# A change to a kernel

A Trainium2 kernel in raw Bass. Each change is traced through the code before it is run; then its result is given, and at the end why.

## The inputs

From the reference program:

~~~python
kernel_name = 'mk_hybrid_d1_jaxref_r8_cb97f6'
~~~

The reference program's inputs, by name, type and shape:

~~~text
L0_attn_a_x: float32 [8, 512, 128]
L0_attn_a_wq: float32 [128, 128]
L0_attn_a_bq: float32 [128]
L0_attn_a_wk: float32 [128, 128]
L0_attn_a_bk: float32 [128]
L0_attn_a_wv: float32 [128, 128]
L0_attn_a_bv: float32 [128]
L0_attn_a_wp: float32 [128, 128]
L0_attn_a_bp: float32 [128]
L0_attn_b_W_attn: float32 [128, 384]
L0_attn_b_b_attn: float32 [384]
L0_attn_b_W_proj: float32 [128, 128]
L0_attn_b_b_proj: float32 [128]
L0_ffn_Wq: float32 [128, 512]
L0_ffn_Wk: float32 [128, 512]
L0_ffn_Ws: float32 [128, 40]
L0_ffn_Wd: float32 [128, 40]
L0_ffn_Wv: float32 [5, 128, 64]
L0_ffn_Wo: float32 [5, 64, 128]
~~~

## The kernel

This version passes the check below. Parts that the changes do not touch are left out, as marked.

~~~python
import numpy as np
import concourse.bass as bass
from concourse import mybir
from contextlib import ExitStack
def attention_and_mixture(nc, x, wa, wp, ba, bv, bp, tab, wqk, wgv, wo, ident_in, mask_in, out):
    F32, F32R, BF = mybir.dt.float32, mybir.dt.float32r, mybir.dt.bfloat16
    ALU, ACT, AX = mybir.AluOpType, mybir.ActivationFunctionType, mybir.AxisListType
    B, T, C = x.shape
    P = 128
    NT = T // P
    ROUNDS = wa.shape[0]
    UNITS = ROUNDS * B
    LAST = UNITS + 3
    EPS = 1e-5
    HA, DA = 16, C // 16
    GA = 4
    SA = HA // GA
    SCALE_A = float(1.0 / np.sqrt(np.float32(DA)))
    SPLITS_Q = (0, 1, 0, 1, 2, 0)
    SPLITS_K = (0, 0, 1, 1, 0, 2)
    NSP = len(SPLITS_Q)
    ROWS_P1 = 96
    ROWS_P2 = ROWS_P1 + 2
    HF, DF, E = 8, 64, wo.shape[0] // 64
# ... lines 25 to 27 left out
    PAIRS = HF // 2
    NG = 2 * HF * E
    NX = E * DF
    ZCH = [(0, 128), (128, 256), (256, NX)]
# ... lines 32 to 43 left out
    with ctx:
# ... lines 45 to 48 left out
        class Signal:
            def __init__(self, name, per, unit=1, times=UNITS):
                self.sem = ctx.enter_context(nc.semaphore(name))
                self.per, self.unit, self.times = per, unit, times
                self.first = per * unit
            def at(self, j, n, lag=0):
                value = j * self.first + ((1 - lag) * self.per + n) * self.unit
                return min(max(value, 0), (self.times + 1) * self.first)
# ... lines 57 to 65 left out
        xl = sb("xl", [P, NT, C])
        xr = sb("xr", [P, NT, C])
        xn = sb("xn", [P, NT, C])
        xnT = sb("xnT", [C, T])
# ... lines 70 to 74 left out
        parts = sb("parts", [P, 2, 3, T], BF)
        Qs = sb("Qs", [ROWS_P2, HA, T], BF)
        Ks = sb("Ks", [ROWS_P2, HA, T], BF)
        Vs = sb("Vs", [P, NT, HA, DA + 1])
# ... lines 79 to 87 left out
        wqk_s = sb("wqk_s", [P, 2 * HF * DF])
        wgv_s = sb("wgv_s", [P, NG + NX])
        wo_s = sb("wo_s", [P, 3, C])
        Qf = sb("Qf", [P, PAIRS, T])
        Kf = sb("Kf", [P, PAIRS, T])
        Pq = sb("Pq", [P, 2, GF * NT, T])
        gate = sb("gate", [P, E, NT, 2 * HF])
        xv = sb("xv", [P, NT, NX])
# ... lines 96 to 112 left out
        ZT = parts[:, :, :, :].rearrange("p q c t -> p (q c t)").bitcast(F32).rearrange("p (c t) -> p c t", c=3)
        S1 = [pb("S1a"), pb("S1b"), pb("S1c")]
# ... lines 115 to 117 left out
        M0_USES = ["rows1",
                   "rows2", "ZT1", "F out",
                   "rows3", "A xnT", "A qp",
                   "A kp",
                   "A yNT", "F xnT", "F gate1", "F gate3", "F k0", "F k1",
                   "rows0", "F k2", "F k3"]
        M1_USES = ["YT6",
# ... lines 125 to 129 left out
                   "YT4", "F gate0", "F gate2", "F q0", "F q1",
                   "YT5", "F q2", "F q3"]
        N_BANKS = [NA_B] * SA + [NF_B] * SF
        NS = SA + SF
        STEPS = NA_B
        F_STEPS = [(6, 8), (6, 9), (7, 6), (7, 8)]
        V_STEPS = [(s, b) for s, bs in ((1, (8, 9)), (2, (1, 3, 5, 8)), (3, (0, 2, 4, 7)), (4, (0, 1, 3, 4, 5, 6, 7)),
                                        (5, (0, 1, 2)))
                   for b in bs]
        N1 = sum(N_BANKS)
        AHEAD = 2
        BEFORE2 = [sum(N_BANKS[:s]) for s in range(NS)]
        BEFORE1 = [sum(N_BANKS[i % NS] for i in range(AHEAD, AHEAD + s)) for s in range(NS)]
        m0_filled = Signal("m0_filled", len(M0_USES), times=LAST)
        m0_drained = Signal("m0_drained", len(M0_USES), times=LAST)
        m1_filled = Signal("m1_filled", len(M1_USES), times=LAST)
        m1_drained = Signal("m1_drained", len(M1_USES), times=LAST)
        s1_filled = Signal("s1_filled", N1, times=LAST)
        s1_read = Signal("s1_read", SA * NA_B, times=LAST)
        s2_filled = Signal("s2_filled", N1, times=LAST)
# ... lines 150 to 160 stand in the diff
        resA_stored = Signal("resA_stored", 1, 16)
        resF_stored = Signal("resF_stored", 1, 16)
        wa_loaded = Signal("wa_loaded", 4, 16)
        scattered = Signal("scattered", 2 * NSP, 16)
        rowsA_in = Signal("rowsA_in", 2 * SA, 16)
        maxF_ready = Signal("maxF_ready", SF * NF_B)
        expF_done = Signal("expF_done", SF * NF_B)
        resA_ready = Signal("resA_ready", 1)
        resF_ready = Signal("resF_ready", 1)
        varA_ready = Signal("varA_ready", 1)
        varF_ready = Signal("varF_ready", 1)
        rstdA_ready = Signal("rstdA_ready", 1)
        rstdF_ready = Signal("rstdF_ready", 1)
        xnA_ready = Signal("xnA_ready", 1)
        xnF_ready = Signal("xnF_ready", 1)
        rot_ready = Signal("rot_ready", 2)
        part0_ready = Signal("part0_ready", 2)
        rest1_ready = Signal("rest1_ready", 2)
        part1_ready = Signal("part1_ready", 2)
        part2_ready = Signal("part2_ready", 2)
# ... lines 181 to 200 left out
        def place(k, use):
            uses = M0_USES if use in M0_USES else M1_USES
            if k == UNITS + 1:
                late = [u for u in uses if u in ("ZT0", "ZT1", "ZT2", "F out")]
# ... lines 205 to 216 left out
            return signal.sem, signal.at(k, place(k, use))
        def steps_of_output(k):
            return ((3, 9), (4, 1)) if k == UNITS + 1 else ((1, 9), (2, 1))
        def s1_free(k, n):
            if n <= 0:
                return (s1_read.sem, s1_read.at(k, n, 0))
            slot = max(i for i in range(NS) if BEFORE1[i] < n)
            group, b = (slot + AHEAD) % NS, n - BEFORE1[slot]
            if group >= SA:
                return expF_done.sem, expF_done.at(k, (group - SA) * NF_B + b, 2)
            done = sum(N_BANKS[(i + AHEAD) % NS] for i in range(slot) if (i + AHEAD) % NS < SA) + b
            return s1_read.sem, s1_read.at(k, done)
        def parts_of(j):
            return dict(a=0 <= j - 1 < UNITS, f=0 <= j - 2 < UNITS, f_end=0 <= j - 3 < UNITS, a_prep=0 <= j < UNITS,
                        f_prep=0 <= j - 1 < UNITS)
        block = ctx.enter_context(nc.Block())
        @block.sync
        def _(sp):
# ... lines 235 to 252 stand in the diff
                    for i in range(2):
                        sp.dma_start(Qs[ROWS_P1 + i:ROWS_P1 + i + 1, GA * group:GA * group + GA, :],
                                     mrowA[i * GA * NT:(i + 1) * GA * NT, :]).then_inc(rowsA_in.sem, 16)
                if f_end:
                    sp.wait_ge(resA_ready.sem, resA_ready.at(j, 1, 2))
                    sp.dma_start(xr[:, :, :], stream(j - 3)).then_inc(xrF_loaded.sem, 16)
                if a:
                    rows(1)
# ... lines 261 to 271 stand in the diff
                    sp.wait_ge(resF_ready.sem, resF_ready.at(j, 1, 3))
                    sp.dma_start(stream(j - 3), res[:, :, :]).then_inc(resF_stored.sem, 16)
# ... lines 274 to 286 stand in the diff
                                         parts[:, qk, order[r], :]).then_inc(scattered.sem, 16)
                if a:
                    sp.wait_ge(resA_ready.sem, resA_ready.at(j, 1, 1))
                    sp.dma_start(stream(j - 1), res[:, :, :]).then_inc(resA_stored.sem, 16)
                if a_prep:
                    rows(0)
            for j in range(LAST):
                iteration(j, **parts_of(j))
            sp.wait_ge(resF_stored.sem, resF_stored.at(UNITS - 1, 1))
        @block.tensor
        def _(pe):
            for s in (m0_filled, m1_filled, s1_filled, s2_filled, y_filled):
                pe.sem_inc(s.sem, s.first)
            pe.wait_ge(consts_loaded.sem, 16 * NSET)
            pe.wait_ge(dve_init.sem, dve_init.per)
            pe.wait_ge(consts_cast.sem, consts_cast.per)
            def iteration(j, a, f, f_end, a_prep, f_prep):
                def skip(use):
                    pe.wait_ge(*free_for(j, use))
                    pe.sem_inc(is_full(use), 1)
                    pe.sem_inc(is_free(use), 1)
                def pass1(slot, b):
                    group, n = (slot + AHEAD) % NS, BEFORE1[slot] + b + 1
                    t = S1[(n - 1) % len(S1)]
                    if group >= SA and b % GF:
                        return
                    if not (a if slot < 2 else f if slot < 6 else a_prep):
                        if b == 0:
                            pe.wait_ge(*s1_free(j, n - 1))
                            pe.sem_inc(s1_filled.sem, N_BANKS[group])
                            if group < SA:
                                pe.sem_inc(s1_read.sem, N_BANKS[group])
                        return
                    if group == 0 and b == 0:
                        pe.wait_ge(scattered.sem, scattered.at(j, 2 * NSP))
# ... lines 322 to 328 stand in the diff
                            nc.tensor.matmul(t[:, col:col + keys], Qs[0:ROWS_P1, hh, qt * P:keys],
                                             Ks[0:ROWS_P1, hh, 0:keys], start=True, stop=False)
                            last = nc.tensor.matmul(t[:, col + qt * P:col + keys], identb[:, :], maskb[:, :],
                                                    start=False, stop=True)
                        last.then_inc(s1_filled.sem, 1)
                    else:
# ... lines 335 to 340 stand in the diff
                    n = BEFORE2[slot] + b + 1
                    t = S2[(n - 1) % len(S2)]
                    if not (a if slot < SA else f):
                        if b == 0:
                            pe.wait_ge(exps_done.sem, exps_done.at(j, n - 1))
# ... lines 346 to 351 stand in the diff
                    if slot < SA:
                        for h, kt, col in BANKS_A2[b]:
                            hh = GA * slot + h
                            last = nc.tensor.matmul(t[:, col:col + T - kt * P], Ks[0:ROWS_P2, hh, kt * P:kt * P + P],
                                                    Qs[0:ROWS_P2, hh, kt * P:T], start=True, stop=True)
                    else:
                        pe.wait_ge(expF_done.sem, expF_done.at(j, NF_B * (slot - SA) + b + 1, 2))
                        for kt in range(NT):
                            last = nc.tensor.transpose(t[:, kt * P:kt * P + P], Pq[:, slot % 2, b, kt * P:kt * P + P],
                                                       ident[:, :])
                    last.then_inc(s2_filled.sem, 1)
                def has_values(slot):
                    return f_end if slot == 0 else a if slot <= SA else f
                def values(slot, kt):
                    group = (slot - 1) % NS
                    if not has_values(slot):
                        if kt == 0:
                            pe.wait_ge(y_copied.sem, y_copied.at(j, slot))
                            pe.sem_inc(y_filled.sem, 1)
# ... lines 371 to 374 left out
                    if group < SA:
# ... lines 376 to 380 left out
                        for h in range(GA):
                            b, col = next((b, c) for b in range(NA_B) for hh, t, c in BANKS_A2[b] if (hh, t) == (h, kt))
                            last = nc.tensor.matmul(Y[32 * h:32 * h + DA + 1, kt * P:T], Vs[:, kt, GA * group + h, :],
                                                    PT[:, group % 2, b, col:col + T - kt * P],
                                                    start=(kt == 0), stop=(kt == NT - 1), tile_position=(0, 32 * h))
                    else:
                        if kt == 0:
                            pe.wait_ge(exps_done.sem, exps_done.at(j, BEFORE2[slot]))
# ... lines 389 to 396 left out
                def rows(group):
                    use = f"rows{group}"
                    if not (a_prep if group == 0 else a):
# ... lines 400 to 406 left out
                def value_transposes(slot):
                    use = f"YT{(slot - 2) % NS}"
                    if not (f_end if slot < 2 else a if slot < 2 + SA else f):
                        return skip(use)
                    pe.wait_ge(y_copied.sem, y_copied.at(j, slot))
                    pe.wait_ge(*free_for(j, use))
                    t = bank(use)
                    for i in range(NT):
                        last = nc.tensor.transpose(t[:, i * P:(i + 1) * P], ySB[:, i * P:(i + 1) * P], ident[:, :])
                    last.then_inc(is_full(use), 1)
                def xn_transposes(use, has):
                    if not has:
                        return skip(use)
                    if use == "A xnT":
                        pe.wait_ge(xnA_ready.sem, xnA_ready.at(j, 1))
                    else:
                        pe.wait_ge(xnF_ready.sem, xnF_ready.at(j, 1, 1))
                    pe.wait_ge(*free_for(j, use))
                    t = bank(use)
                    for i in range(NT):
                        last = nc.tensor.transpose(t[:, i * P:(i + 1) * P], xn[:, i, :], ident[:, :])
                    last.then_inc(is_full(use), 1)
                def a_project(use):
                    if not a_prep:
                        return skip(use)
                    if use == "A q":
                        pe.wait_ge(wa_loaded.sem, wa_loaded.at(j, 4))
                        pe.wait_ge(*drained(j, "A xnT"))
# ... lines 435 to 437 left out
                    nc.tensor.matmul(t[:, :], wa_s[:, w, :], xnT[:, :], start=True, stop=True).then_inc(is_full(use), 1)
                def a_project_values():
                    if not a_prep:
# ... lines 441 to 443 left out
                    for i in range(NT):
                        last = nc.tensor.matmul(t[:, i * C:(i + 1) * C], xnT[:, i * P:(i + 1) * P], wa_s[:, 4, :],
# ... lines 446 to 456 left out
                def a_output():
                    if not a:
                        return skip("A out")
                    pe.wait_ge(xrA_loaded.sem, xrA_loaded.at(j, 3, 1))
                    pe.wait_ge(*drained(j, "A yNT"))
                    pe.wait_ge(*free_for(j, "A out"))
                    t = bank("A out")
                    for i in range(NT):
                        last = nc.tensor.matmul(t[:, i * C:(i + 1) * C], yT[:, i * P:(i + 1) * P], wp_s[:, :],
                                                start=True, stop=True)
                    last.then_inc(is_full("A out"), 1)
                def f_project(p):
                    for i, use in enumerate((f"F q{p}", f"F k{p}")):
                        if not f_prep:
                            skip(use)
                            continue
                        pe.wait_ge(*free_for(j, use))
                        t = bank(use)
                        w0 = i * HF * DF + p * P
                        nc.tensor.matmul(t[:, :], wqk_s[:, w0:w0 + P], xnT[:, :], start=True,
                                         stop=True).then_inc(is_full(use), 1)
                def f_gates(i):
                    use = f"F gate{i}"
                    if not f_prep:
# ... lines 481 to 486 stand in the diff
                                     start=True, stop=True).then_inc(is_full(use), 1)
                def z_transposes(c):
                    use = f"ZT{c}"
                    if not f_end:
                        return skip(use)
                    if c == 0:
                        pe.wait_ge(z_acc.sem, z_acc.at(j, HF - 1, 3))
                    lo, hi = ZCH[c]
                    pe.wait_ge(*free_for(j, use))
                    t = bank(use)
                    for i in range(NT):
                        zi = Z[:, i, :, :].rearrange("p e d -> p (e d)")
                        last = nc.tensor.transpose(t[0:hi - lo, i * P:(i + 1) * P], zi[:, lo:hi], ident[:, :])
                    last.then_inc(is_full(use), 1)
                def f_output():
                    if not f_end:
                        return skip("F out")
                    pe.wait_ge(*drained(j, "ZT2"))
                    pe.wait_ge(*drained(j, "ZT1"))
                    pe.wait_ge(*free_for(j, "F out"))
                    t = bank("F out")
                    for i in range(NT):
                        for c, (lo, hi) in enumerate(ZCH):
                            last = nc.tensor.matmul(t[:, i * C:(i + 1) * C], ZT[0:hi - lo, c, i * P:(i + 1) * P],
                                                    wo_s[0:hi - lo, c, :], start=(c == 0), stop=(c == 2))
# ... lines 512 to 517 stand in the diff
                        if b < N_BANKS[slot]:
                            pass2(slot, b)
# ... lines 520 to 526 stand in the diff
                        if at == (2, 6):
                            a_project("A q")
                        if at == (2, 7):
                            a_project("A qp")
                        if at == (3, 4):
                            a_project("A k")
                            a_project("A kp")
                        if at == (5, 3):
                            a_project_values()
                        if at == (5, 2):
# ... lines 537 to 553 stand in the diff
                            z_transposes(1)
                            z_transposes(2)
                        if at == out_step:
                            f_output()
            for j in range(LAST):
                iteration(j, **parts_of(j))
        @block.scalar
        def _(act):
            for s in (exps_done, expF_done, y_copied, part0_ready, part1_ready, sig_e):
                act.sem_inc(s.sem, s.first)
            act.wait_ge(consts_loaded.sem, 16 * NSET)
            nc.scalar.activation(identb[:, :], ident[:, :], ACT.Copy).then_inc(consts_cast.sem, 1)
            nc.scalar.activation(maskb[:, :], maskf, ACT.Copy).then_inc(consts_cast.sem, 1)
            def iteration(j, a, f, f_end, a_prep, f_prep):
                def drain(use, dst, src):
                    act.wait_ge(*filled(j, use))
                    nc.scalar.activation(dst, src, ACT.Copy).then_inc(is_free(use), 1)
                def exps(slot, b):
                    n = BEFORE2[slot] + b + 1
                    if b == 0:
                        act.wait_ge(y_filled.sem, y_filled.at(j, slot))
                    act.wait_ge(s2_filled.sem, s2_filled.at(j, n))
# ... lines 576 to 584 left out
                def exps_f(slot, b):
# ... lines 586 to 590 left out
                    nc.scalar.activation(Pq[:, g % 2, b, :], S1[(n - 1) % len(S1)][:, :], ACT.Exp,
                                         bias=nmaxF[:, GF * g + h, qt:qt + 1],
                                         accum_out=denF[:, qt, GF * g + h:GF * g + h + 1]).then_inc(expF_done.sem, 1)
                def rows(group):
                    if not (a_prep if group == 0 else a):
                        return
                    act.wait_ge(rowsA_in.sem, rowsA_in.at(j, 2 * group, 1 if group else 0))
                    drain(f"rows{group}", mrowA[:, :], bank(f"rows{group}")[:, :].bitcast(BF)[0:2 * GA * NT, 0:P])
                def part0(qk):
                    act.wait_ge(rot_ready.sem, rot_ready.at(j, qk + 1))
                    if qk == 0:
                        act.wait_ge(scattered.sem, scattered.at(j, 0))
                    nc.scalar.activation(parts[:, qk, 0, :], rot, ACT.Copy).then_inc(part0_ready.sem, 1)
                def part1(qk):
                    act.wait_ge(rest1_ready.sem, rest1_ready.at(j, qk + 1))
                    nc.scalar.activation(parts[:, qk, 1, :], rot2, ACT.Copy).then_inc(part1_ready.sem, 1)
                def f_copies(p):
                    act.wait_ge(expF_done.sem, expF_done.at(j, NF_B * (p + 1), 2))
                    act.wait_ge(*filled(j, f"F q{p}"))
                    nc.scalar.activation(Qf[:, p, :], bank(f"F q{p}")[:, :], ACT.Copy,
                                         scale=SCALE_F).then_inc(is_free(f"F q{p}"), 1)
                    drain(f"F k{p}", Kf[:, p, :], bank(f"F k{p}")[:, :])
                def f_gates(i):
                    use = f"F gate{i}"
                    if i == 0:
                        act.wait_ge(v_mult.sem, v_mult.at(j, v_mult.per, 2))
                    act.wait_ge(*filled(j, use))
                    nc.scalar.activation(gate[:, :, i, :], bank(use)[:, 0:NG].rearrange("p (e g) -> p e g", e=E), ACT.Copy)
                    nc.scalar.activation(xv[:, i, :], bank(use)[:, NG:NG + NX], ACT.Copy).then_inc(is_free(use), 1)
                z_step, out_step = steps_of_output(j)
                for slot in range(NS):
                    for b in range(STEPS):
                        if 2 <= slot < 6 and 1 <= b <= NF_B and f:
                            exps_f(slot, b - 1)
                        if b < N_BANKS[slot] and (a if slot < SA else f):
                            exps(slot, b)
                        at = (slot, b)
                        if b == 8 and (f_end if slot == 0 else a if slot <= SA else f):
                            act.wait_ge(y_filled.sem, y_filled.at(j, slot + 1))
                            nc.scalar.activation(ySB[:, :], Y[:, :], ACT.Copy).then_inc(y_copied.sem, 1)
                        if at == (5, 2) and a:
                            drain("A yNT", yT[:, :], bank("A yNT")[:, :])
                        if b == 3 and (slot + 1) % NS < SA:
                            rows((slot + 1) % NS)
                        if at == (2, 5) and a_prep:
                            act.wait_ge(*filled(j, "A v", 1))
                            act.wait_ge(*filled(j, "F k3", 1))
                            drain("A xnT", xnT[:, :], bank("A xnT")[:, :])
                        if at in ((2, 9), (3, 9)) and a_prep:
# ... lines 640 to 645 stand in the diff
                        if at in F_STEPS and f_prep:
                            f_copies(F_STEPS.index(at))
                        if at == (6, 5) and f_prep:
                            f_gates(0)
                            f_gates(1)
                        if at == (6, 6) and f_prep:
                            f_gates(2)
                            f_gates(3)
                        if at == z_step and f_end:
                            for c in range(3):
                                lo, hi = ZCH[c]
                                if c == 0:
                                    act.wait_ge(scattered.sem, scattered.at(j, 0))
                                drain(f"ZT{c}", ZT[0:hi - lo, c, :], bank(f"ZT{c}")[0:hi - lo, :])
                        if at == (6, 7) and f_prep:
                            act.wait_ge(*drained(j, "F gate2"))
                            act.wait_ge(*drained(j, "F gate3"))
                            nc.scalar.activation(wv_s[:, :, :, :].rearrange("p e t h -> p (e t) h"),
                                                 gate[:, :, :, 0:HF].rearrange("p e t h -> p (e t) h"),
                                                 ACT.Exp, scale=-1.0).then_inc(sig_e.sem, 1)
            for j in range(LAST):
                iteration(j, **parts_of(j))
        @block.vector
        def _(dve):
            for s in (m0_drained, m1_drained, s1_read, maxF_ready, resA_ready, resF_ready, varA_ready, varF_ready, xnA_ready,
# ... lines 671 to 683 stand in the diff
                    for i in range(NT):
                        last = nc.vector.bn_stats(stats[:, i, :], src[:, i, :])
                    last.then_inc(chain.sem, 1)
                    dve.wait_ge(chain.sem, chain.at(j, 1, lag))
                    for i in range(NT):
                        last = nc.vector.bn_aggr(mv[:, i, :], stats[:, i, :])
                    last.then_inc(chain.sem, 1)
                    dve.wait_ge(chain.sem, chain.at(j, 2, lag))
                    nc.vector.tensor_scalar(var_eps[:, :], mv[:, :, 1], EPS, None, ALU.add).then_inc(var_ready.sem, 1)
                def normalise(src, rstd_ready, xn_ready, lag):
                    dve.wait_ge(rstd_ready.sem, rstd_ready.at(j, 1, lag))
                    for i in range(NT):
                        last = nc.vector.tensor_scalar(xn[:, i, :], src[:, i, :], mv[:, i, 0:1], rstd[:, i:i + 1],
                                                       ALU.subtract, ALU.mult)
                    last.then_inc(xn_ready.sem, 1)
                def rotate(qk, half):
                    use = (("A q", "A qp"), ("A k", "A kp"))[qk][half]
                    if qk == 0 and half == 0:
                        dve.wait_ge(wa_loaded.sem, wa_loaded.at(j, 4))
                    if qk and half == 0:
                        dve.wait_ge(part2_ready.sem, part2_ready.at(j, 1))
                    dve.wait_ge(*filled(j, use))
                    nc.vector.scalar_tensor_tensor((rot, rot2)[half], bank(use)[:, :],
                                                   ba_s[:, 2 * qk + half:2 * qk + half + 1], tab_s[:, half, :],
                                                   ALU.add, ALU.mult).then_inc(is_free(use), 1)
                    if half:
                        for use in (("A q", "A qp"), ("A k", "A kp"))[qk]:
                            dve.wait_ge(*drained(j, use))
                        nc.vector.tensor_tensor(rot, rot, rot2, ALU.add).then_inc(rot_ready.sem, 1)
                def a_values():
                    dve.wait_ge(y_filled.sem, y_filled.at(j, SA + 1))
                    dve.wait_ge(*filled(j, "A v"))
                    nc.vector.tensor_tensor(
                        Vs[:, :, :, 0:DA], bank("A v")[:, :].rearrange("p (t h d) -> p t h d", t=NT, h=HA),
                        bv_s[:, :].rearrange("p (h d) -> p h d", h=HA).unsqueeze(1).broadcast_to([P, NT, HA, DA]),
                        ALU.add).then_inc(is_free("A v"), 1)
                def maxima(slot, b):
                    group, n = (slot + AHEAD) % NS, BEFORE1[slot] + b + 1
                    dve.wait_ge(s1_filled.sem, s1_filled.at(j, n))
                    t = S1[(n - 1) % len(S1)]
# ... lines 724 to 739 left out
                def split_maxima(group, lag):
# ... lines 741 to 746 left out
                    dve.wait_ge(*filled(j, f"rows{before}", 1 if group == 1 else 0))
# ... lines 748 to 751 left out
                def a_norm(g):
                    dve.wait_ge(*filled(j, f"YT{g}"))
                    v = bank(f"YT{g}")[:, :].rearrange("p (t h r) -> p t h r", t=NT, h=GA)
                    nc.vector.reciprocal(recA[:, :, :], v[:, :, :, DA]).then_inc(normA_chain.sem, 1)
                    dve.wait_ge(normA_chain.sem, normA_chain.at(j, g + 1, 1))
                    nc.vector.tensor_tensor(
                        yN[:, :, GA * DA * g:GA * DA * (g + 1)].rearrange("p t (h d) -> p t h d", h=GA), v[:, :, :, 0:DA],
                        recA[:, :, :].unsqueeze(3).broadcast_to([P, NT, GA, DA]),
# ... lines 760 to 767 left out
                def f_compare(e):
                    if e == 0:
                        dve.wait_ge(*drained(j, "F gate2"))
                        dve.wait_ge(*drained(j, "F gate3"))
# ... lines 772 to 815 left out
                def f_mix_weights():
                    dve.wait_ge(expF_done.sem, expF_done.at(j, expF_done.per, 2))
# ... lines 818 to 824 left out
                def f_mix(g, h, lag):
# ... lines 826 to 831 left out
                    if hh == 1:
                        dve.wait_ge(v_acc.sem, v_acc.at(j, v_acc.per, lag))
                    if hh > 2:
                        dve.wait_ge(z_acc.sem, z_acc.at(j, hh - 2, lag))
                    nc.vector.tensor_tensor(ztmp[:, hh % 2, :, :, :] if hh else Z[:, :, :, :],
                                            y[:, :, h:h + 1, :].broadcast_to([P, NT, E, DF]),
                                            wz[:, :, :, hh].rearrange("p e t -> p t e").unsqueeze(3).broadcast_to([P, NT, E, DF]),
                                            ALU.mult).then_inc(z_mult.sem, 1)
                    if h == GF - 1:
                        dve.wait_ge(z_mult.sem, z_mult.at(j, GF * g + GF, lag))
                        dve.sem_inc(is_free(f"YT{SA + g}"), 1)
                def f_output():
                    dve.wait_ge(xrF_loaded.sem, xrF_loaded.at(j, 1, 3))
                    dve.wait_ge(resA_stored.sem, resA_stored.at(j, 1, 2))
                    dve.wait_ge(*filled(j, "F out"))
                    nc.vector.tensor_tensor(res[:, :, :].rearrange("p t c -> p (t c)"), bank("F out")[:, :],
                                            xr[:, :, :].rearrange("p t c -> p (t c)"), ALU.add).then_inc(resF_ready.sem, 1)
                    dve.wait_ge(resF_ready.sem, resF_ready.at(j, 1, 3))
                    dve.sem_inc(is_free("F out"), 1)
                z_step, out_step = steps_of_output(j)
                for slot in range(NS):
# ... lines 853 to 858 stand in the diff
                        at = (slot, b)
                        if b in (1, 3) and slot in (0, 1, 6, 7) and (f if slot > 1 else f_end):
                            if (slot, b) == (6, 1):
                                f_mix_weights()
                            f_mix((slot - 2) % NS - SA, b // 2, 3 if slot < 2 else 2)
                        if at == (1, 6) and a_prep:
                            dve.wait_ge(xlA_loaded.sem, xlA_loaded.at(j, 1))
                            variances(xl, lnA_chain, varA_ready, 0)
                        if at in ((2, 6), (2, 7), (3, 5), (3, 6)) and a_prep:
                            rotate(*divmod(((2, 6), (2, 7), (3, 5), (3, 6)).index(at), 2))
                        if at == (1, 9) and a_prep:
                            normalise(xl, rstdA_ready, xnA_ready, 0)
                        if at == (5, 9) and f_prep:
                            normalise(res, rstdF_ready, xnF_ready, 1)
                        if at == (5, 3) and a_prep:
                            a_values()
                        if at == (5, 5) and a:
                            a_output()
                        if at in ((6, 7), (6, 8)) and f_prep:
                            for e in ((0, 1), (2, 3, 4))[b - 7]:
                                f_compare(e)
                        if at in ((6, 9), (7, 0)) and f_prep:
                            f_count(slot - 6)
                        if at in ((7, 1), (7, 2), (7, 9)) and f_prep:
                            f_sigmoid((1, 2, 9).index(b))
                        if at in V_STEPS and f:
                            f_value_product(*divmod(V_STEPS.index(at), E))
                        if at == out_step and f_end:
                            f_output()
                        if at == (5, 7) and f_prep:
                            variances(res, lnF_chain, varF_ready, 1)
                        if b == 0 and 2 <= slot < 2 + SA and a:
                            a_norm(slot - 2)
            for j in range(LAST):
                iteration(j, **parts_of(j))
        @block.gpsimd
        def _(pool):
            for s in (rstdA_ready, rstdF_ready, outA_chain, rest1_ready, part2_ready, masked, v_acc, z_acc):
                pool.sem_inc(s.sem, s.first)
            pool.wait_ge(dve_init.sem, dve_init.per)
            def iteration(j, a, f, f_end, a_prep, f_prep):
                def mask(slot, b):
                    pool.wait_ge(exps_done.sem, exps_done.at(j, BEFORE2[slot] + b + 1))
                    tiles = PT[:, slot % 2, b, :].rearrange("p (k c) -> p k c", c=P)
                    if len(BANKS_A2[b]) == 2:
                        v, pattern = tiles[:, 0::BANKS_A2[b][1][2] // P, :], [[0, 2], [1, P]]
                    else:
                        v, pattern = tiles[:, 0, :], [[1, P]]
                    last = nc.gpsimd.affine_select(out=v, in_=v, compare_op=ALU.is_ge, fill=0.0, base=0,
                                                   pattern=pattern, channel_multiplier=-1)
                    last.then_inc(masked.sem, 1)
                def deviations(var_ready, rstd_ready, lag):
                    pool.wait_ge(var_ready.sem, var_ready.at(j, 1, lag))
                    nc.gpsimd.tensor_tensor(rstd[:, :], var_eps[:, :], minus_half[:, :], ALU.pow).then_inc(rstd_ready.sem, 1)
                def rest1(qk):
                    pool.wait_ge(part0_ready.sem, part0_ready.at(j, qk + 1))
                    nc.gpsimd.tensor_tensor(rot2, rot, parts[:, qk, 0, :], ALU.subtract).then_inc(rest1_ready.sem, 1)
                def part2(qk):
                    pool.wait_ge(part1_ready.sem, part1_ready.at(j, qk + 1))
                    nc.gpsimd.tensor_tensor(parts[:, qk, 2, :], rot2, parts[:, qk, 1, :],
                                            ALU.subtract).then_inc(part2_ready.sem, 1)
# ... lines 920 to 937 left out
                for slot in range(NS):
                    for b in range(STEPS):
# ... lines 940 to 942 left out
                        if at == (1, 6) and a_prep:
                            deviations(varA_ready, rstdA_ready, 0)
                        if at in ((2, 9), (3, 9)) and a_prep:
                            rest1(slot - 2)
                        if at in ((3, 3), (4, 3)) and a_prep:
                            part2(slot - 3)
                        if at == (4, 8) and a:
                            pool.wait_ge(xrA_loaded.sem, xrA_loaded.at(j, 3, 1))
                            pool.wait_ge(resF_stored.sem, resF_stored.at(j, 1, 3))
                            nc.gpsimd.tensor_tensor(res[:, :, :], xr[:, :, :],
# ... lines 953 to 956 left out
                        if at == (5, 7) and f_prep:
# ... lines 958 to 962 left out
def kernel(L0_attn_a_x, L0_attn_a_wq, L0_attn_a_bq, L0_attn_a_wk, L0_attn_a_bk, L0_attn_a_wv, L0_attn_a_bv, L0_attn_a_wp,
# ... lines 964 to 968 left out
    B, T, C = x.shape
# ... lines 970 to 991 left out
    E, _, DH = Wv.shape
    HE = L0_ffn_Ws.shape[1]
    gates = np.concatenate([np.asarray(w).reshape(C, HE // E, E) for w in (L0_ffn_Ws, L0_ffn_Wd)], 1)
    arrays = {
# ... lines 996 to 1002 left out
        "wqk": np.concatenate([np.asarray(L0_ffn_Wq), np.asarray(L0_ffn_Wk)], 1),
        "wgv": np.concatenate([gates.transpose(0, 2, 1).reshape(C, 2 * HE), Wv.transpose(1, 0, 2).reshape(C, E * DH)], 1),
        "wo": Wo.reshape(E * DH, C),
# ... lines 1006 to 1012 left out
    args.append(nc.dram_tensor("out_x", (B, T, C), mybir.dt.float32, kind="ExternalOutput").ap())
# ... lines 1014 to 1016 left out
~~~

## The check

Each version is built for the chip and then run in the instruction-level simulator with its race detector on. The run must end, and the outputs must be finite and agree with the reference within bounds. A version can fail by a data race, a semaphore race, a deadlock, NaN or inf, wrong values, a read of memory that it has not written, or a refusal by the build. The simulator fills memory that was never written with NaN and refuses most reads of bytes that still belong to an earlier tile. The race detector takes semaphore waits and drains, with what follows from them, as order. Queue order serves between TensorE's matmuls and transposes, except in the row-tile case below; on another engine it does not order a compute instruction's write after an earlier compute instruction's read, whatever the distance. It also counts as data races, when nothing orders them, two engines on one PSUM bank and 32-partition quadrant, reads included; two matmuls from different row tiles of one tiling mode into one bank and quadrant; and two Pool instructions in which different Q7 cores both read or both write the same 16 partitions, the cores being counted from each operand's start partition. A wait on an engine's compute instruction covers its earlier compute instructions. Most reads of SBUF or PSUM bytes last written under another tensor's name are refused, padding included.

## Change 1, to the kernel above

~~~diff
--- before.py
+++ after.py
@@ -150,11 +150,12 @@
         exps_done = Signal("exps_done", N1, times=LAST)
         y_filled = Signal("y_filled", NS, times=LAST)
         y_copied = Signal("y_copied", NS, times=LAST)
-        NSET = 6
+        NSET = 2
         consts_loaded = Signal("consts_loaded", NSET, 16)
-        x_copied = Signal("x_copied", B, 16)
+        weights_loaded = Signal("weights_loaded", 4, 16)
+        ones_ready = Signal("ones_ready", 1)
         consts_cast = Signal("consts_cast", 2)
-        dve_init = Signal("dve_init", 6)
+        dve_init = Signal("dve_init", 3)
         xlA_loaded = Signal("xlA_loaded", 1, 16)
         xrA_loaded = Signal("xrA_loaded", 3, 16)
         xrF_loaded = Signal("xrF_loaded", 1, 16)
@@ -235,18 +236,12 @@
             for s in (xlA_loaded, xrA_loaded, xrF_loaded, resA_stored, resF_stored, wa_loaded, scattered,
                       rowsA_in):
                 sp.sem_inc(s.sem, s.first)
-            for b in range(B):
-                sp.dma_start(out[b], x[b]).then_inc(x_copied.sem, 16)
             sp.dma_start(ident[:, :], ident_in).then_inc(consts_loaded.sem, 16)
             sp.dma_start(maskf, mask_in).then_inc(consts_loaded.sem, 16)
-            sp.dma_start(wqk_s[:, :], wqk).then_inc(consts_loaded.sem, 16)
-            sp.dma_start(wgv_s[:, :], wgv).then_inc(consts_loaded.sem, 16)
-            sp.dma_start(wo_s[:, 0:2, :], wo[0:256, :].rearrange("(c p) n -> p c n", p=P)).then_inc(consts_loaded.sem, 16)
-            sp.dma_start(wo_s[0:NX - 256, 2, :], wo[256:NX, :]).then_inc(consts_loaded.sem, 16)
-            sp.wait_ge(x_copied.sem, 16 * B)
-            sp.wait_ge(dve_init.sem, dve_init.per)
             def stream(u):
                 return out[u % B].rearrange("(t p) c -> p t c", p=P)
+            def stream_in(u):
+                return (x if u < B else out)[u % B].rearrange("(t p) c -> p t c", p=P)
             def iteration(j, a, f, f_end, a_prep, f_prep):
                 def rows(group):
                     sp.wait_ge(*drained(j, f"rows{group}"))
@@ -261,11 +256,16 @@
                 if a_prep:
                     sp.wait_ge(xnA_ready.sem, xnA_ready.at(j, 1, 1))
                     sp.wait_ge(resF_stored.sem, resF_stored.at(j, 1, 4))
-                    sp.dma_start(xl[:, :, :], stream(j)).then_inc(xlA_loaded.sem, 16)
+                    sp.dma_start(xl[:, :, :], stream_in(j)).then_inc(xlA_loaded.sem, 16)
                     sp.wait_ge(*drained(j, "A v", 1))
                     for dst, src in ((wa_s, wa), (ba_s, ba), (bv_s, bv), (tab_s, tab)):
                         dst = dst[:, :] if len(dst.shape) == 2 else dst[:, :, :]
                         sp.dma_start(dst, src[j // B]).then_inc(wa_loaded.sem, 16)
+                if j == 0:
+                    sp.dma_start(wqk_s[:, :], wqk).then_inc(weights_loaded.sem, 16)
+                    sp.dma_start(wgv_s[:, :], wgv).then_inc(weights_loaded.sem, 16)
+                    sp.dma_start(wo_s[:, 0:2, :], wo[0:256, :].rearrange("(c p) n -> p c n", p=P)).then_inc(weights_loaded.sem, 16)
+                    sp.dma_start(wo_s[0:NX - 256, 2, :], wo[256:NX, :]).then_inc(weights_loaded.sem, 16)
                 if a:
                     rows(2)
                 if f_end:
@@ -274,13 +274,13 @@
                 if a:
                     sp.wait_ge(resF_ready.sem, resF_ready.at(j, 1, 3))
                     sp.wait_ge(resA_ready.sem, resA_ready.at(j, 1, 2))
-                    sp.dma_start(xr[:, :, :], stream(j - 1)).then_inc(xrA_loaded.sem, 16)
+                    sp.dma_start(xr[:, :, :], stream_in(j - 1)).then_inc(xrA_loaded.sem, 16)
                     sp.dma_start(wp_s[:, :], wp[(j - 1) // B]).then_inc(xrA_loaded.sem, 16)
                     sp.dma_start(bp_s[:, :], bp[(j - 1) // B]).then_inc(xrA_loaded.sem, 16)
                     rows(3)
                 if a_prep:
                     sp.wait_ge(s2_filled.sem, s2_filled.at(j, BEFORE2[SA]))
-                    for qk, (dst, order) in enumerate(((Qs, SPLITS_Q), (Ks, SPLITS_K))):
+                    for qk, (dst, order) in enumerate(((Qs, SPLITS_Q), (Ks, SPLITS_K))[:1 if j < 2 else 2]):
                         sp.wait_ge(part2_ready.sem, part2_ready.at(j, qk + 1))
                         for r in range(NSP):
                             sp.dma_start(dst[DA * r:DA * r + DA, :, :],
@@ -322,7 +322,8 @@
                     if group == SA and b == 0:
                         pe.wait_ge(*drained(j, "F q3", 1))
                         pe.wait_ge(*drained(j, "F k3", 1))
-                    pe.wait_ge(*s1_free(j, (n if group < SA else n + 1) - len(S1)))
+                    alone = group >= SA and j == UNITS + 1
+                    pe.wait_ge(*s1_free(j, (n if group < SA or alone else n + 1) - len(S1)))
                     if group < SA:
                         for h, qt, col in BANKS_A1[b]:
                             hh, keys = GA * group + h, (qt + 1) * P
@@ -335,6 +336,8 @@
                         pair, qt = group - SA, b // GF
                         for h in range(GF):
                             own = slice(DF * h, DF * h + DF)
+                            if alone and h:
+                                pe.wait_ge(*s1_free(j, n + h - len(S1)))
                             nc.tensor.matmul(S1[(n - 1 + h) % len(S1)][:, :], Qf[own, pair, qt * P:qt * P + P],
                                              Kf[own, pair, :], start=True, stop=True).then_inc(s1_filled.sem, 1)
                 def pass2(slot, b):
@@ -346,6 +349,8 @@
                             pe.sem_inc(s2_filled.sem, N_BANKS[slot])
                             pe.sem_inc(exps_done.sem, N_BANKS[slot])
                         return
+                    if b == 0 and slot == 0:
+                        pe.wait_ge(ones_ready.sem, 1)
                     if b == 0 and slot < SA:
                         pe.wait_ge(rowsA_in.sem, rowsA_in.at(j, 2 * slot + 2, 1))
                     pe.wait_ge(exps_done.sem, exps_done.at(j, n - len(S2)))
@@ -481,6 +486,7 @@
                         return skip(use)
                     pe.wait_ge(*free_for(j, use))
                     if i == 0:
+                        pe.wait_ge(weights_loaded.sem, 16 * weights_loaded.per)
                         pe.wait_ge(*drained(j, "F xnT"))
                     t = bank(use)
                     nc.tensor.matmul(t[:, 0:NG + NX], xnT[:, i * P:(i + 1) * P], wgv_s[:, :],
@@ -512,6 +518,14 @@
                     last.then_inc(is_full("F out"), 1)
                 z_step, out_step = steps_of_output(j)
                 for slot in range(NS):
+                    early = j == 1 and slot == SA + 2
+                    if early:
+                        value_transposes(slot)
+                        xn_transposes("F xnT", f_prep)
+                        for i in range(NT):
+                            f_gates(i)
+                        for p in range(PAIRS // 2):
+                            f_project(p)
                     for b in range(STEPS):
                         if b < N_BANKS[(slot + AHEAD) % NS]:
                             pass1(slot, b)
@@ -520,7 +534,7 @@
                         if b % 2 == 1 and b < 2 * NT:
                             values(slot, b // 2)
                         at = (slot, b)
-                        if b == 0:
+                        if b == 0 and not early:
                             value_transposes(slot)
                         if at == (2, 4):
                             xn_transposes("A xnT", a_prep)
@@ -537,17 +551,17 @@
                             a_y_transposes()
                         if at == (5, 4):
                             a_output()
-                        if at == (6, 1):
+                        if at == (6, 1) and not early:
                             xn_transposes("F xnT", f_prep)
                         if b == 3 and (slot + 1) % NS < SA:
                             rows((slot + 1) % NS)
-                        if at == (6, 5):
+                        if at == (6, 5) and not early:
                             f_gates(0)
                             f_gates(1)
-                        if at == (6, 6):
+                        if at == (6, 6) and not early:
                             f_gates(2)
                             f_gates(3)
-                        if at in F_STEPS:
+                        if at in F_STEPS and not early:
                             f_project(F_STEPS.index(at))
                         if at == z_step:
                             z_transposes(0)
@@ -640,6 +654,12 @@
                             part0(slot - 2)
                         if at in ((3, 3), (4, 3)) and a_prep:
                             part1(slot - 3)
+                        if at == (4, 4) and a_prep and j < 2:
+                            act.wait_ge(s2_filled.sem, s2_filled.at(j, BEFORE2[SA]))
+                            act.wait_ge(part2_ready.sem, part2_ready.at(j, 2))
+                            for r in range(NSP):
+                                nc.scalar.dma_start(Ks[DA * r:DA * r + DA, :, :],
+                                                    parts[:, 1, SPLITS_K[r], :]).then_inc(scattered.sem, 16)
                         if at == (6, 1) and f_prep:
                             act.wait_ge(*filled(j, "A v"))
                             drain("F xnT", xnT[:, :], bank("F xnT")[:, :])
@@ -671,13 +691,9 @@
                       xnF_ready, rot_ready, nmb_ready, v_mult, z_mult, lnA_chain, lnF_chain, maxA_chain,
                       normA_chain, pick_chain, mix_chain):
                 dve.sem_inc(s.sem, s.first)
-            nc.vector.memset(Qs[:, :, :], 0.0).then_inc(dve_init.sem, 1)
-            nc.vector.memset(Ks[:, :, :], 0.0).then_inc(dve_init.sem, 1)
             nc.vector.memset(Y[:, :], 0.0).then_inc(dve_init.sem, 1)
             nc.vector.memset(Vs[:, :, :, :], 1.0).then_inc(dve_init.sem, 1)
             nc.vector.memset(minus_half[:, :], -0.5).then_inc(dve_init.sem, 1)
-            dve.wait_ge(dve_init.sem, 5)
-            nc.vector.memset(Ks[ROWS_P1:ROWS_P2, :, :], 1.0).then_inc(dve_init.sem, 1)
             dve.wait_ge(dve_init.sem, dve_init.per)
             def iteration(j, a, f, f_end, a_prep, f_prep):
                 def variances(src, chain, var_ready, lag):
@@ -853,6 +869,8 @@
                     nxt = (slot + 1) % NS
                     if nxt < SA and (a if nxt else a_prep):
                         split_maxima(nxt, 1 if nxt else 0)
+                    if j == 0 and slot == SA:
+                        nc.vector.memset(Ks[ROWS_P1:ROWS_P2, :, :], 1.0).then_inc(ones_ready.sem, 1)
                     for b in range(STEPS):
                         if b < N_BANKS[(slot + AHEAD) % NS] and (a if slot < 2 else f if slot < 6 else a_prep):
                             maxima(slot, b)
~~~

### Trace

1. Inventory, in diff order.
 - Signals: NSET 6→2, `x_copied` removed, `weights_loaded` (4×16) and `ones_ready` added, `dve_init` 6→3.
 - sync prologue: the DRAM copy x→out, four weight loads and two waits are removed. `stream_in` is added.
 - sync loop: `xl` reads `stream_in(j)`. Weight loads are issued once at j == 0.
 - sync loop: `xr` for attention reads `stream_in(j-1)`. The Ks scatter leaves this queue for j < 2.
 - PE pass1: `alone` changes the S1 bank waits in the last iteration.
 - PE pass2: waits `ones_ready` at slot 0.
 - PE f_gates: waits `weights_loaded` ≥ 64.
 - PE loop: `early` at j == 1, slot 6 moves YT, F xnT, gates and projections 0 and 1 forward.
 - ACT: issues six Ks scatters for j < 2.
 - DVE: memsets of Qs and Ks removed, and the ones memset of Ks rows 96..97 moved to j == 0, slot 4.

2. Constants. `consts_loaded` now has two DMAs, ident and mask, so 16*NSET = 32 is the full count. `dve_init` has Y, Vs and minus_half, three increments, and `per` is 3. `weights_loaded` gets no initial increment and four DMAs of 16, so the wait for 64 is full completion. `ones_ready` gets one increment and is waited for at 1. These counts close.

3. Does a read of `out` now precede its writing? For u < B both the `xl` and attention `xr` loads read x. The f_end load reads `stream(j - 3)` from out, and unit j-3 was stored there by the `resA_stored` DMA of iteration j-2. The DVE wait `resA_stored.at(j,1,2)` is j*16+(-1+1)*16 = 16j, and it precedes the overwrite of res. For u ≥ B, `xl` waits `resF_stored.at(j,1,4)` = 16(j-2), as before. With the x copy gone, nothing else writes out beforehand, so no write-write conflict is added.

4. Weight readers. `wgv_s` is read by f_gates after the wait on gate 0. `wqk_s` is read by f_project: at j = 1 the early block issues gates first, and in other iterations (6,5) precedes (6,8). `wo_s` is first read at j = 3, on the same PE queue after that wait. This closes.

5. Early block at j = 1. f is false, so YT4 is skipped. M1 order is YT4, gate0, gate2, q0, q1; M0 order is F xnT, gate1, gate3, k0, k1. The block issues xnT, gates 0..3, then q0, k0, q1, k1, which matches per bank. Can ACT be stuck behind a PE instruction that comes later? ACT reaches (6,1), (6,5), (6,6), (6,8) and (6,9). With f false it has no exps in slot 6, and its slot 5 work rests on PE work already issued. `F_STEPS` 0 and 1 are removed at slot 6 only, since `early` is false at slot 7. No cycle shows in the printed lines.

6. `alone` at j = UNITS+1: h = 0 waits for n - 3, and h = 1 waits for n + 1 - 3, each the last use of its own bank. The old form waited for n + 1 - 3 once, covering both. Each matmul therefore still follows the reader of its bank.

7. Ks scatter on ACT for j < 2: it waits `s2_filled.at(j, BEFORE2[SA])`, meaning pass2 no longer reads Ks, and `part2_ready.at(j,2)`. part2(1) runs on Pool at (4,3), after ACT's part1 at (4,3), and ACT issues at (4,4), so no cycle is visible. Six Qs DMAs on sync plus six Ks DMAs on ACT total 12 × 16, the full 2*NSP. PE waits for the full count. The Trainium skill's DMA page says that only the full count means all data landed, and here the full count is the one used.

8. Ones memset. It writes Ks partitions 96 and 97. Scatter writes and pass1 (`Ks[0:ROWS_P1]`) stay below 96. The first pass2 with a true is j = 1, and it waits `ones_ready`. The start partition of 96 is unchanged. This closes.

9. What else did the removed memsets supply? The removed lines are `nc.vector.memset(Qs[:, :, :], 0.0)` and the same for Ks, covering all 98 partitions. The remaining writers are:
 - the scatters, `dst[DA * r:DA * r + DA, :, :]` for r = 0..5;
 - the row DMAs, to Qs rows 96 and 97;
 - the ones memset, to Ks rows 96 and 97.
 Do the scatters cover rows 0..95? That needs DA = 16.

10. Fixing DA. `HA, DA = 16, C // 16`. `xnT = sb("xnT", [C, T])` limits C to 128. The scatter source `parts[:, qk, order[r], :]` holds 128·T elements and its destination DA·16·T, so DA = 8 and C = 128. T is consistent too: uses F gate0..F gate3 give NT = 4 and T = 512, and NT*C = 512 columns fill one bank. The six splits therefore cover 6 × 8 = 48 rows, partitions 0..47.

11. Partitions 48..95 of Qs and Ks thus had only the zero memset as writer. Pass1 reads `Qs[0:ROWS_P1, hh, ...]` and `Ks[0:ROWS_P1, hh, 0:keys]` with ROWS_P1 = 96, and pass2 reads 0:98. The contraction takes in 48 partitions that no printed line writes. First read: iteration j = 0, slot 6, group (6+2)%8 = 0, b = 0, with a_prep true, after the scatter wait. Those bytes are the simulator's NaN fill, and NaN in a contraction row spoils every score. Could a left-out line fill them? `dve_init` now counts exactly the three printed memsets, and the removed pair were the ones that initialised these tensors. No printed line replaces them.

12. Ranking. The DMA split, early block, `alone` waits and stream change close on the printed lines. The missing padding of 48..95 is met on every schedule at the first score matmul, and its root is a read of never-written SBUF. The forecast is a failure by reading unwritten memory.

Verdict before the run: it reads memory that it has not written, or goes out of bounds (chance of passing: 7 in 100).

### Result

The version read memory that it had not written, or went out of bounds.

~~~text
RuntimeError: Attempt to read data for sbuf tensor Qs (id: 25) accessed memory that's partially uninitialized
~~~

## Trying a fix

Step 11 found it: sbuf tensor Qs (id: 25) is partially uninitialized because partitions 48..95 lost their zero memset. Ks has the same gap. A repair must zero both below ROWS_P1 before the scatters; DVE's slot 0 at j == 0 keeps this out of the prologue.

~~~diff
--- before.py
+++ after.py
@@ -870,4 +870,7 @@
                     if nxt < SA and (a if nxt else a_prep):
                         split_maxima(nxt, 1 if nxt else 0)
+                    if j == 0 and slot == 0:
+                        nc.vector.memset(Qs[0:ROWS_P1, :, :], 0.0)
+                        nc.vector.memset(Ks[0:ROWS_P1, :, :], 0.0)
                     if j == 0 and slot == SA:
                         nc.vector.memset(Ks[ROWS_P1:ROWS_P2, :, :], 1.0).then_inc(ones_ready.sem, 1)
~~~

Both operands get finite zeros in partitions 48..95. The memsets precede DVE's rot_ready increments; part0_ready, rest1_ready, part1_ready and part2_ready carry that order to both scatter queues, and scattered carries it to PE. Rows 96 and 97 stay disjoint, and dve_init still counts 3. The risk is a second fault hidden by the early stop, in the split scatter, the early block or a left-out line; a pass is likelier. Chance of passing: 80 in 100.

The patched version passed the check.

The run confirms that zeros in partitions 48..95 of Qs and Ks suffice, and that DVE's order reaches both scatter queues without a new wait; the patched version was not run on a chip. The patch cures the fault. It gives up part of the change: DVE again zeroes rows 0..95, now ahead of its first `variances`. DVE's prologue, where the removed memsets stood, would serve too. The Ks memset was not tested alone. The "must" of the try is too strict: only rows 48..95 lacked a writer. The order before the scatters is needed because these memsets also cover rows 0..47; zeros confined to rows 48..95 would need order only before the first matmul that reads them.

## Why change 1 failed

The rule, from the check and the message, is that a matmul may not read never-written bytes; it reads each row that it contracts, padding between the splits and row 96 included.

In the starting kernel the two full memsets, followed by the `dve_init` waits of sync and PE, gave this protection.

On a chip (not run) leftover SBUF contents in both operands would be multiplied into the scores. The code sets nothing to zero there, so harm is to be expected unless the leftovers happen to cancel or be zero.

The trace in hindsight. Steps 9 to 11 decided it, and they hold. One side remark is false: step 1 says that `alone` changes the waits "in the last iteration". `LAST = UNITS + 3` makes the last iteration j = UNITS + 2, and `alone` holds at j = UNITS + 1, as step 6 says, which is the last iteration with `f` true. The forecast does not rest on it. The slot arithmetic in step 11, "(6+2)%8 = 0", rests on NS = 8, since SF is set in left-out lines; `F_STEPS` and the slots 6 and 7 used in the loops support it. The result settles the doubt in step 11 about a left-out line filling the rows: none does for Qs. The patched version keeps the early block, the `alone` waits, the ACT scatter and `stream_in`, and its pass fits steps 3 to 8, which found no fault there.

To carry over. When a change removes a whole-tensor memset, compare the partitions the remaining writers cover with the partition range each matmul contracts, zero padding between blocks included. If the memset moves to another place or engine, look for an order, by a wait or by what follows from one, before every queue that overwrites or reads part of it.
